# Summing several edge pairs of a span in one PSUM tile before a single add into the node accumulator (ordered path of the GNN kernel)

A Trainium2 kernel in Tile, reviewed for correctness before it was run.

## The reference

~~~python
import numpy as np
import jax
import jax.numpy as jnp
def _softmax(x, axis=-1):
    return jax.nn.softmax(x, axis=axis)
def _gelu(x):
    return jax.nn.gelu(x, approximate=True)
def _silu(x):
    return jax.nn.silu(x)
def _sigmoid(x):
    return jax.nn.sigmoid(x)
def _layernorm(x, axis=-1, eps=1e-05):
    m = jnp.mean(x, axis=axis, keepdims=True)
    v = jnp.var(x, axis=axis, keepdims=True)
    return (x - m) / jnp.sqrt(v + eps)
def _scatter_add(tgt, idx, src, axis=0):
    return tgt.at[idx].add(src)
def _segment_sum(src, seg, n):
    return jax.ops.segment_sum(src, seg, n)
kernel_name = 'mk_gnn_resnorm_d1_gnn_r16_c835c6'
def setup_inputs(seed: int=0):
    np.random.seed(seed)
    _w = jnp.asarray
    def _rec_inputs():
        import jax
        import jax.numpy as jnp
        _gk = jax.random.key(seed)
        x = -0.0006008 + 1.001 * jax.random.normal(jax.random.fold_in(_gk, 1), (6250, 256), jnp.float32)
        src = jax.random.randint(jax.random.fold_in(_gk, 2), (100000,), 0, 6250, jnp.int32)
        dst = jnp.minimum((6250 * jax.random.uniform(jax.random.fold_in(_gk, 3), (100000,)) ** 2.0).astype(jnp.int32), 99999)
        _o = jnp.argsort(dst, stable=True)
        src = src[_o]
        dst = dst[_o]
        edge_attr_32 = 0.000398968 + 1.00027 * jax.random.normal(jax.random.fold_in(_gk, 11), (100000, 32), jnp.float32)
        edge_type_3 = jax.random.randint(jax.random.fold_in(_gk, 13), (100000,), 0, 3, jnp.int32)
        return (x, src, dst, edge_attr_32, edge_type_3)
    x, src, dst, edge_attr_32, edge_type_3 = _rec_inputs()
    def _L0_gnn_setup():
        import jax, jax.numpy as jnp
        import numpy as np
        N_NODES = 625
        N_EDGES = 10000
        D = 256
        NUM_REL = 3
        NUM_DISTS = 32
        N_LAYERS = 3
        def _gcn_forward(x, edge_index, edge_type, edge_attr, weights, roots, biases, edge_w, edge_b):
            n = x.shape[0]
            src, dst = (edge_index[0], edge_index[1])
            ew = edge_attr @ edge_w + edge_b
            rel_masks = [(edge_type == i).astype(x.dtype) for i in range(NUM_REL)]
            inv_cnt = [1.0 / jnp.maximum(jax.ops.segment_sum(m, dst, num_segments=n), 1.0) for m in rel_masks]
            for l in range(N_LAYERS):
                residual = x
                msg = jax.nn.relu(x[src] * ew)
                out = jnp.zeros((n, D), dtype=x.dtype)
                for i in range(NUM_REL):
                    h = jax.ops.segment_sum(msg * rel_masks[i][:, None], dst, num_segments=n)
                    h = h * inv_cnt[i][:, None]
                    out = out + h @ weights[l, i]
                out = out + x @ roots[l] + biases[l]
                x = residual + jax.nn.relu(out)
            return x
        key = jax.random.key(seed)
        ks = jax.random.split(key, 12)
        s = 1.0 / np.sqrt(D)
        inp = {'x': jax.random.normal(ks[0], (N_NODES, D), dtype=jnp.float32), 'edge_index': jax.random.randint(ks[1], (2, N_EDGES), 0, N_NODES, dtype=jnp.int32), 'edge_type': jax.random.randint(ks[2], (N_EDGES,), 0, NUM_REL, dtype=jnp.int32), 'edge_attr': jax.random.normal(ks[3], (N_EDGES, NUM_DISTS), dtype=jnp.float32), 'weights': jax.random.normal(ks[4], (N_LAYERS, NUM_REL, D, D), dtype=jnp.float32) * s, 'roots': jax.random.normal(ks[5], (N_LAYERS, D, D), dtype=jnp.float32) * s, 'biases': jax.random.normal(ks[6], (N_LAYERS, D), dtype=jnp.float32) * 0.01, 'edge_w': jax.random.normal(ks[7], (NUM_DISTS, D), dtype=jnp.float32) * (1.0 / np.sqrt(NUM_DISTS)), 'edge_b': jax.random.normal(ks[8], (D,), dtype=jnp.float32) * 0.01}
        return inp
    _L0_gnn_all = _L0_gnn_setup()
    _L0_gnn_in = {k: v for k, v in _L0_gnn_all.items() if k in ('weights', 'roots', 'biases', 'edge_w', 'edge_b')}
    del _L0_gnn_all
    return {'x': x, 'src': src, 'dst': dst, 'edge_attr_32': edge_attr_32, 'edge_type_3': edge_type_3, 'L0_gnn_weights': _L0_gnn_in['weights'], 'L0_gnn_roots': _L0_gnn_in['roots'], 'L0_gnn_biases': _L0_gnn_in['biases'], 'L0_gnn_edge_w': _L0_gnn_in['edge_w'], 'L0_gnn_edge_b': _L0_gnn_in['edge_b']}
def reference(x, src, dst, edge_attr_32, edge_type_3, L0_gnn_weights, L0_gnn_roots, L0_gnn_biases, L0_gnn_edge_w, L0_gnn_edge_b):
    import jax
    import jax.numpy as jnp
    def _L0_gnn_ref(x, edge_index, edge_type, edge_attr, weights, roots, biases, edge_w, edge_b):
        import jax, jax.numpy as jnp
        import numpy as np
        N_NODES = 625
        N_EDGES = 10000
        D = 256
        NUM_REL = 3
        NUM_DISTS = 32
        N_LAYERS = 3
        def _gcn_forward(x, edge_index, edge_type, edge_attr, weights, roots, biases, edge_w, edge_b):
            n = x.shape[0]
            src, dst = (edge_index[0], edge_index[1])
            ew = edge_attr @ edge_w + edge_b
            rel_masks = [(edge_type == i).astype(x.dtype) for i in range(NUM_REL)]
            inv_cnt = [1.0 / jnp.maximum(jax.ops.segment_sum(m, dst, num_segments=n), 1.0) for m in rel_masks]
            for l in range(N_LAYERS):
                residual = x
                msg = jax.nn.relu(x[src] * ew)
                out = jnp.zeros((n, D), dtype=x.dtype)
                for i in range(NUM_REL):
                    h = jax.ops.segment_sum(msg * rel_masks[i][:, None], dst, num_segments=n)
                    h = h * inv_cnt[i][:, None]
                    out = out + h @ weights[l, i]
                out = out + x @ roots[l] + biases[l]
                x = residual + jax.nn.relu(out)
            return x
        return _gcn_forward(x, edge_index, edge_type, edge_attr, weights, roots, biases, edge_w, edge_b)
    edge_index = jnp.stack([src, dst])
    x = _layernorm(x + _L0_gnn_ref(x, edge_index, edge_type_3, edge_attr_32, L0_gnn_weights, L0_gnn_roots, L0_gnn_biases, L0_gnn_edge_w, L0_gnn_edge_b), axis=-1)
    return x
_drawn_inputs = setup_inputs
def setup_inputs(seed=0):
    import zlib
    import numpy as np
    out = dict(_drawn_inputs(seed))
    spreads = {}
    factors = {'L0_gnn_biases': 8.0, 'L0_gnn_edge_b': 8.0}
    for name, (base, spread) in spreads.items():
        noise = np.random.default_rng([zlib.crc32(name.encode()), seed]).standard_normal(out[name].shape)
        drawn = base * np.exp(spread * noise) if base else spread * noise
        out[name] = jnp.asarray(drawn.astype(out[name].dtype))
    for name, factor in factors.items():
        out[name] = (out[name] * factor).astype(out[name].dtype)
    return out
~~~

## The kernel before

This version passed the check below.

Parts that the change does not touch are left out, as marked.

~~~python
from contextlib import ExitStack
import concourse.bass as bass
import concourse.tile as tile
from concourse import mybir
from concourse.masks import make_identity
from concourse._compat import with_exitstack
F32 = mybir.dt.float32
BF = mybir.dt.bfloat16
I32 = mybir.dt.int32
AF = mybir.ActivationFunctionType
ALU = mybir.AluOpType
AX = mybir.AxisListType
PSUM = bass.MemoryType.PSUM
DRAM = bass.MemoryType.DRAM
EPS = 1e-5
def split_edges(n_edges):
    for p in range(128, 0, -1):
        if n_edges % p == 0:
            return p, n_edges // p
@with_exitstack
def general_path(
    ctx: ExitStack,
# ... lines 23 to 34 left out
):
    nc = tc.nc
    P = 128
    N, D = x.shape
    E, A = edge_attr.shape
    L, R = weights.shape[:2]
    NT = (N + P - 1) // P
    NP = NT * P
    K = R * NP
    HI = K // P
    NLAST = N - (NT - 1) * P
    EP, ET = split_edges(E)
    S = P - 1
    T = 4 * ((E // S + 1 + 3) // 4)
    ROWS = T * S + 1
    A1 = A + 1
    W = A + 3
    PAD = float(K + 1)
    DC = D // P
    NB = (R + 1) * DC
    const = ctx.enter_context(tc.tile_pool(name="const", bufs=1))
    dram = ctx.enter_context(tc.tile_pool(name="dram", bufs=1, space=DRAM))
    table = dram.tile([ROWS, W], F32, name="table")
    attr_t = dram.tile([A1, T * P], F32, name="attr_t")
    sums = dram.tile([K, D], F32, name="sums")
    x_mid = [dram.tile([N, D], F32, name=f"x_mid{l}") for l in range(L - 1)]
# ... lines 61 to 63 left out
    def after_all(ins, earlier):
        for e in earlier:
            tc.add_manual_dep(ins.ins, e.ins.name, mybir.DependencyInfo(
                mybir.DependencyClass.Sync, mybir.DependencyReason.DATA))
    ident = const.tile([P, P], F32, name="ident")
    make_identity(nc, ident)
    ident_b = const.tile([P, P], BF, name="ident_b")
    nc.vector.tensor_copy(ident_b, ident)
    iota_f = const.tile([P, P], F32, name="iota_f")
    nc.gpsimd.iota(iota_f, pattern=[[1, P]], base=0, channel_multiplier=0,
                   allow_small_or_imprecise_dtypes=True)
    rel = const.tile([P, P], F32, name="rel")
    nc.gpsimd.iota(rel, pattern=[[1, P]], base=0, channel_multiplier=-1,
                   allow_small_or_imprecise_dtypes=True)
    row_f = const.tile([P, 1], F32, name="row_f")
    nc.gpsimd.iota(row_f, pattern=[[1, 1]], base=0, channel_multiplier=1,
                   allow_small_or_imprecise_dtypes=True)
    before = const.tile([P, P], F32, name="before")
    nc.vector.tensor_scalar(before, rel, 0.0, None, op0=ALU.is_gt)
    after = const.tile([P, P], F32, name="after")
    nc.vector.tensor_scalar(after, rel, 0.0, None, op0=ALU.is_lt)
    shift = const.tile([P, P], F32, name="shift")
    nc.vector.tensor_scalar(shift, rel, 1.0, None, op0=ALU.is_equal)
    ones = const.tile([P, P], F32, name="ones")
    nc.vector.memset(ones, 1.0)
    b_sb = const.tile([1, L, D], F32, name="b_sb")
    nc.scalar.dma_start(b_sb, biases[None, :, :])
    ew_sb = const.tile([A1, D], F32, name="ew_sb")
    nc.scalar.dma_start(ew_sb[:A, :], edge_w)
    nc.scalar.dma_start(ew_sb[A:A1, :], edge_b[None, :])
    x0 = const.tile([P, NT, D], F32, name="x0")
# ... lines 95 to 99 left out
    inv = const.tile([P, HI], F32, name="inv")
    src_i = const.tile([P, T], I32, name="src_i")
    seg = const.tile([P, T], F32, name="seg")
    row_i = const.tile([P, T], I32, name="row_i")
    GA = 8
    with tc.tile_pool(name="keys", bufs=1) as keys, tc.tile_pool(name="hot", bufs=3) as hot, \
            tc.tile_pool(name="hist", bufs=1, space=PSUM) as hist_p:
        zero = keys.tile([P, 2048], F32, name="zero")
# ... lines 108 to 114 left out
        pad = keys.tile([P, W], F32, name="pad")
# ... lines 116 to 121 left out
        dst_i = keys.tile([EP, ET], I32, name="dst_i")
        nc.sync.dma_start(dst_i, dst.rearrange("(p t) -> p t", p=EP))
        typ_i = keys.tile([EP, ET], I32, name="typ_i")
        nc.sync.dma_start(typ_i, edge_type.rearrange("(p t) -> p t", p=EP))
        src_e = keys.tile([EP, ET], I32, name="src_e")
        nc.sync.dma_start(src_e, src.rearrange("(p t) -> p t", p=EP))
        lo_i = keys.tile([EP, ET], I32, name="lo_i")
        nc.vector.tensor_scalar(lo_i, dst_i, P - 1, None, op0=ALU.bitwise_and)
        hi_i = keys.tile([EP, ET], I32, name="hi_i")
        nc.vector.tensor_scalar(hi_i, dst_i, 7, None, op0=ALU.arith_shift_right)
        lo = keys.tile([EP, ET], BF, name="lo")
        nc.vector.tensor_copy(lo, lo_i)
        hi = keys.tile([EP, ET], BF, name="hi")
        nc.vector.scalar_tensor_tensor(hi, typ_i, float(NT), hi_i, op0=ALU.mult, op1=ALU.add)
        meta = keys.tile([EP, ET, 3], F32, name="meta")
        nc.vector.memset(meta[:, :, 0], 1.0)
        key = keys.tile([EP, ET], F32, name="key")
# ... lines 139 to 141 left out
        iota_b = keys.tile([P, HI if HI > P else P], BF, name="iota_b")
        nc.gpsimd.iota(iota_b, pattern=[[1, iota_b.shape[1]]], base=0, channel_multiplier=0,
                       allow_small_or_imprecise_dtypes=True)
        before_b = keys.tile([P, P], BF, name="before_b")
        nc.vector.tensor_copy(before_b, before)
        def one_hots(t0, g):
            oh_lo = hot.tile([EP, GA, P], BF, name="oh_lo")
            nc.vector.tensor_tensor(oh_lo[:, :g], iota_b[:EP, None, :P].to_broadcast([EP, g, P]),
                                    lo[:, t0:t0 + g, None].to_broadcast([EP, g, P]), op=ALU.is_equal)
            oh_hi = hot.tile([EP, GA, HI], BF, name="oh_hi")
# ... lines 152 to 154 left out
        count_p = hist_p.tile([P, HI], F32, name="count_p")
# ... lines 156 to 161 left out
        count = keys.tile([P, HI], F32, name="count")
        nc.vector.tensor_copy(count, count_p)
        least1 = keys.tile([P, HI], F32, name="least1")
        nc.vector.tensor_scalar(least1, count, 1.0, None, op0=ALU.max)
        nc.vector.reciprocal(inv, least1)
        run_a = keys.tile([P, HI], F32, name="run_a")
        run_b = keys.tile([P, HI], F32, name="run_b")
# ... lines 169 to 175 left out
        first_p = hist_p.tile([P, HI], F32, name="first_p")
        nc.tensor.matmul(first_p, before, count, start=True, stop=False)
        nc.tensor.matmul(first_p, ones, cur, start=False, stop=True)
        first = keys.tile([P, HI], F32, name="first")
        nc.vector.tensor_copy(first, first_p)
        used_p = hist_p.tile([P, HI], F32, name="used_p")
        nc.tensor.matmul(used_p, ident, first, start=True, stop=False, skip_group_check=True)
        place = keys.tile([EP, ET], F32, name="place")
        puts = []
        place_i = keys.tile([EP, ET], I32, name="place_i")
        with tc.tile_pool(name="rank", bufs=3) as rank, \
                tc.tile_pool(name="rank_p", bufs=2, space=PSUM) as rank_p:
            for t0 in range(0, ET, GA):
                g = min(GA, ET - t0)
                rec = rank.tile([EP, GA, W], F32, name="rec", bufs=4)
# ... lines 191 to 194 left out
                for h0 in range(0, g, 4):
                    h = min(4, g - h0)
                    row_p = rank_p.tile([P, 4, P], F32, name="row_p")
# ... lines 198 to 201 left out
                    lo_t = rank.tile([P, 4, P], F32, name="lo_t")
                    nc.vector.tensor_scalar(lo_t[:, :h, :EP], row_p[:, :h, :EP], row_f, None,
                                            op0=ALU.is_equal)
                    same = rank.tile([EP, 4, P], BF, name="same")
# ... lines 206 to 210 left out
                    for i0 in range(0, h, 2):
                        n = min(2, h - i0)
                        at_p = rank_p.tile([EP, 2, HI], F32, name="at_p")
                        for i in range(i0, i0 + n):
                            used = rank.tile([P, HI], F32, name="used", bufs=4)
# ... lines 216 to 223 left out
                        mine = rank.tile([EP, 2, HI], F32, name="mine")
# ... lines 225 to 235 left out
    with tc.tile_pool(name="prep1", bufs=1) as prep1, tc.tile_pool(name="prep", bufs=3) as prep, \
            tc.tile_pool(name="prep_p", bufs=2, space=PSUM) as prep_p:
        key1 = prep1.tile([P, T], F32, name="key1")
        for t0 in range(0, T, GA):
            g = min(GA, T - t0)
            rec = prep.tile([P, GA, W], F32, name="rec_s")
# ... lines 242 to 246 left out
            turned = prep.tile([A1, GA, P], F32, name="turned")
            for h0 in range(0, g, 4):
                h = min(4, g - h0)
                turn_p = prep_p.tile([A1, 4, P], F32, name="turn_p")
# ... lines 251 to 255 left out
        begins = prep1.tile([P, T, 2], F32, name="begins")
        for c0 in range(0, T, 512):
            c1 = min(T, c0 + 512)
            prev_p = prep_p.tile([P, 512], F32, name="prev_p")
# ... lines 260 to 262 left out
            seg_p = prep_p.tile([P, 512], F32, name="prev_p")
# ... lines 264 to 266 left out
        nowhere = prep1.tile([P, 1], F32, name="nowhere")
        nc.vector.tensor_scalar(nowhere, row_f, PAD, None, op0=ALU.add)
        minus = prep1.tile([P, 1], F32, name="minus")
        nc.vector.tensor_scalar(minus, nowhere, 1.0, -1.0, op0=ALU.add, op1=ALU.mult)
        done = prep1.tile([P, 1], F32, name="done")
        nc.vector.tensor_scalar(done, row_f, 0.0, None, op0=ALU.is_gt)
        for c0 in range(0, T, 200):
            c1 = min(T, c0 + 200)
            to_p = prep_p.tile([P, 200, 2], F32, name="to_p")
            for t0 in range(c0, c1, 4):
                h = min(4, c1 - t0)
                oh = prep.tile([P, 4, P], F32, name="oh_seg")
# ... lines 279 to 283 left out
            to = prep.tile([P, 200, 2], F32, name="to")
            nc.vector.tensor_copy(to[:, :c1 - c0], to_p[:, :c1 - c0])
            row_s = prep.tile([P, 200], F32, name="row_s")
# ... lines 287 to 290 left out
    state = ctx.enter_context(tc.tile_pool(name="state", bufs=1))
    x_sb = state.tile([P, NT, D], F32, name="x_sb")
    edge = ctx.enter_context(tc.tile_pool(name="edge", bufs=3))
    wpool = ctx.enter_context(tc.tile_pool(name="wpool", bufs=1))
    node = ctx.enter_context(tc.tile_pool(name="node", bufs=1))
    eps = const.tile([P, 1], F32, name="eps")
    nc.vector.memset(eps, EPS)
    def edge_phase(l, x_rows, readers):
        with tc.tile_pool(name=f"edge_p{l}", bufs=3, space=PSUM) as edge_p:
            last, puts = None, []
            for t0 in range(0, T, 2):
                if t0 % GA == 0:
                    g = min(GA, T - t0)
                    at = edge.tile([A1, GA, P], F32, name="at", bufs=2)
                    nc.sync.dma_start(at[:, :g, :].rearrange("a g p -> a (g p)"),
                                      attr_t[:, t0 * P:(t0 + g) * P])
                xs = edge.tile([P, 2, D], F32, name="xs", bufs=2)
                ew_p = edge_p.tile([P, 2, D], F32, name="ew_p")
# ... lines 309 to 314 left out
                oh = edge.tile([P, 2, P], F32, name="oh")
                nc.vector.tensor_tensor(oh, iota_f[:, None, :].to_broadcast([P, 2, P]),
                                        seg[:, t0:t0 + 2, None].to_broadcast([P, 2, P]), op=ALU.is_equal)
                prod = edge.tile([P, 2, D], F32, name="prod", bufs=2)
                nc.vector.tensor_mul(prod, ew_p, xs)
                msg = edge.tile([P, 2, D], F32, name="msg", bufs=2)
                nc.scalar.activation(msg, prod, AF.Relu)
                sum_p = edge_p.tile([P, 2, D], F32, name="sum_p")
# ... lines 323 to 329 left out
                res = edge.tile([P, 2, D], F32, name="res", bufs=2)
# ... lines 331 to 340 left out
    def load_weights(l):
        w_sb = wpool.tile([P, NB, D], F32, name="w_sb")
# ... lines 343 to 345 left out
    def node_phase(l, w_sb, x_in, x_out, puts):
        loads = []
        rows = sums.rearrange("(r c p) d -> c p r d", r=R, p=P)
        with tc.tile_pool(name=f"node_p{l}", bufs=2, space=PSUM) as node_p:
            for c in range(NT):
                n = P if c < NT - 1 else NLAST
                h = node.tile([P, R, D], F32, name="h", bufs=2)
                loads.append(nc.sync.dma_start(h, rows[c]))
                after_all(loads[-1], puts)
                hs = node.tile([P, R, D], F32, name="hs")
                nc.vector.tensor_mul(hs, h, inv[:, c::NT, None].to_broadcast([P, R, D]))
                t_p = node_p.tile([P, NB, P], F32, name="t_p")
# ... lines 358 to 361 left out
                t_s = node.tile([P, NB, P], F32, name="t_s")
                nc.scalar.activation(t_s[:, :NB // 2], t_p[:, :NB // 2], AF.Copy)
                nc.vector.tensor_copy(t_s[:, NB // 2:], t_p[:, NB // 2:])
                o_p = node_p.tile([P, D], F32, name="o_p")
# ... lines 366 to 373 left out
                y = node.tile([P, D], F32, name="y")
                nc.vector.tensor_add(y, x_sb[:, c, :], x0[:, c, :])
                stats = node.tile([P, nc.vector.BN_STATS_DIM], F32, name="stats")
                nc.vector.bn_stats(stats, y)
                mv = node.tile([P, nc.vector.BN_AGGR_DIM], F32, name="mv")
                nc.vector.bn_aggr(mv, stats)
                std = node.tile([P, 1], F32, name="std")
                nc.scalar.activation(std, mv[:, 1:2], AF.Sqrt, bias=eps)
                rstd = node.tile([P, 1], F32, name="rstd")
                nc.vector.reciprocal(rstd, std)
                o_s = node.tile([P, D], F32, name="o_s", bufs=2)
                nc.vector.tensor_scalar(o_s, y, mv[:, 0:1], rstd, op0=ALU.subtract, op1=ALU.mult)
                nc.sync.dma_start(out[c * P:c * P + n, :], o_s[:n, :])
        return loads
    readers = zeroed
    for l in range(L):
# ... lines 390 to 393 left out
def ordered_path(ctx, tc, x, attr_laid, A, weights, roots, biases, edge_w, edge_b, out, src, src_i, seg, place_i, consts, x_root,
                 first_rows, node_i):
    nc = tc.nc
    P = 128
    N, D = x.shape
    E = src.shape[0]
    L, R = weights.shape[:2]
    NT = (N + P - 1) // P
    T = (E + P - 1) // P
    T -= T % -2
    U = T // 2
    assert OCT * A == P
    DC = D // P
    WK = R * WIN
    AHEAD = 9
    order, _, moved, least, most = schedule(N, E, 1)
    reach = []
    for u, (lo, hi) in enumerate(zip(least, most)):
        if u < order[0]:
            reach.append((ASIDE + lo, ASIDE + hi))
        elif lo // RING == hi // RING:
            reach.append((lo % RING, hi % RING))
        else:
            reach.append((0, RING - 1))
    ident, ones, iota_w = consts
    dram = ctx.enter_context(tc.tile_pool(name="dram_o", bufs=1, space=DRAM))
    x_mid = [dram.tile([N, D], F32, name=f"x_mid{l}") for l in range(L - 1)]
    big = ctx.enter_context(tc.tile_pool(name="big", bufs=1))
    ew_sb = big.tile([P, D], F32, name="ew_sb")
    for j in range(OCT):
        nc.scalar.dma_start(ew_sb[j * A:(j + 1) * A, :], edge_w)
    bias = big.tile([P, 2, D], BF, name="bias")
    with tc.tile_pool(name="bias_s", bufs=1) as bias_s:
        left = bias_s.tile([P, D], F32, name="left")
        nc.scalar.dma_start(left, edge_b[None, :].to_broadcast([P, D]))
        row_i = bias_s.tile([P, 1], I32, name="row_i")
        nc.vector.tensor_copy(row_i, node_i)
        nc.vector.tensor_scalar(row_i, row_i, A - 1, None, op0=ALU.bitwise_and)
        row = bias_s.tile([P, 1], F32, name="row")
        nc.vector.tensor_copy(row, row_i)
        is_row = bias_s.tile([P, PARTS], F32, name="is_row")
        part = bias_s.tile([P, D], BF, name="part")
        rows_of = bias_s.tile([P, D], F32, name="rows_of")
        nc.vector.memset(rows_of, 0.0)
        for k in range(PARTS):
            nc.vector.tensor_scalar(is_row[:, k:k + 1], row, float(k), None, op0=ALU.is_equal)
            nc.vector.tensor_copy(part, left)
            nc.vector.tensor_sub(left, left, part)
            nc.vector.scalar_tensor_tensor(rows_of, part, is_row[:, k:k + 1], rows_of, op0=ALU.mult, op1=ALU.add)
        for i in range(2):
            nc.vector.tensor_copy(bias[:, i, :], rows_of)
    x_all = big.tile([P, NT, D], F32, name="x_all")
    acc = big.tile([P, DC + 1, R, ASIDE + 2 * P + WIN], F32, name="acc")
    inv = big.tile([P, NT, R], F32, name="inv")
    zero = big.tile([P, 1], F32, name="zero_o")
    nc.vector.memset(zero, 0.0)
    eps = big.tile([P, 1], F32, name="eps")
    nc.vector.memset(eps, EPS)
    full_ones = big.tile([P, P], BF, name="full_ones")
    nc.vector.memset(full_ones, 1.0)
    for c in range(DC + 1):
        if c < DC // 2:
            nc.vector.memset(acc[:, c], 0.0)
        else:
            nc.scalar.activation(acc[:, c].rearrange("p r n -> p (r n)"),
                                 zero.to_broadcast([P, R * (ASIDE + 2 * P + WIN)]), AF.Copy)
    nc.vector.memset(x_all[:, NT - 1, :], 0.0)
    for rows_of in x_mid:
        nc.scalar.dma_start(rows_of[:P, :], x_all[:, NT - 1, :])
    came = big.tile([P, 2 * FIRST, P], F32, name="came")
    came_i = came.bitcast(I32)
    edge = ctx.enter_context(tc.tile_pool(name="edge", bufs=2))
    rows = ctx.enter_context(tc.tile_pool(name="rows", bufs=ROWS))
    wpool = ctx.enter_context(tc.tile_pool(name="wpool", bufs=1))
    o_pool = ctx.enter_context(tc.tile_pool(name="o_p", bufs=1, space=PSUM))
    r_pool = ctx.enter_context(tc.tile_pool(name="r_p", bufs=1, space=PSUM))
    at_groups = list(dict.fromkeys(u // GROUP for u in order))
    def first_of(p, n):
        return p == 0 or order[p - 1] // n != order[p] // n
    def last_of(p, n):
        return p == U - 1 or order[p + 1] // n != order[p] // n
    def load_x(c0):
        n = min(6, NT - 1 - c0)
        if n > 0:
            nc.scalar.dma_start(x_all[:, c0:c0 + n, :], x[c0 * P:(c0 + n) * P, :].rearrange("(c p) d -> p c d", p=P))
# ... lines 479 to 481 left out
    def load_root(l):
        r_sb = wpool.tile([P, DC, D], F32, name="r_sb")
        nc.sync.dma_start(r_sb, roots[l].rearrange("(c p) e -> p c e", p=P))
        b_sb = wpool.tile([P, D], F32, name="b_sb")
        nc.sync.dma_start(b_sb, biases[l:l + 1, :].to_broadcast([P, D]))
        return r_sb, b_sb
    def load_at(g):
        at = edge.tile([P, GROUP // OCT, 2, P], F32, name="at", bufs=3)
        nc.sync.dma_start(at.rearrange("p o i e -> p (o i e)"), attr_laid[g])
        return at
    def find_came():
        e = 2 * P * order[0]
        nc.scalar.dma_start(came_i.rearrange("p t e -> p (t e)"),
                            src[e:e + 2 * FIRST * P][None, :].to_broadcast([P, 2 * FIRST * P]))
        for t in range(2 * FIRST):
            nc.vector.tensor_scalar(came[:, t, :], came_i[:, t, :], node_i[:, 0:1], None, op0=ALU.is_equal)
    def layer(l, r_sb, b_sb, ats, early, pools):
        h_pool = pools.enter_context(tc.tile_pool(name="h_p", bufs=2, space=PSUM))
        ew_pool = pools.enter_context(tc.tile_pool(name="ew_p", bufs=OCT, space=PSUM))
        starts = schedule(N, E, LAG)[1]
        moved = schedule(N, E, LAG)[2]
        x_rows = x if l == 0 else x_mid[l - 1]
        w_sb = wpool.tile([P, R * DC, D], F32, name="w_sb")
        CH = DC + 1 if l == 0 else DC
        xs, ew_ps, ohs, h_ps, o_ps, rs = {}, {}, {}, {}, {}, {}
        x0s, mvs, oh_bs, t_ss, places = {}, {}, {}, {}, []
        r_next, ats_next, early_next = (None, None), {}, {}
# ... lines 509 to 518 left out
        def make_ew(o):
            n = min(OCT, U - OCT * o)
            banks = [ew_pool.tile([P, 2, D], F32, name="ew_p") for _ in range(n)]
            for j in range(n):
                ew_ps[OCT * o + j] = banks[j]
                nc.tensor.matmul(banks[j].rearrange("p i d -> p (i d)"), full_ones[j * A:j * A + PARTS, :],
                                 bias[j * A:j * A + PARTS].rearrange("p i d -> p (i d)"), start=True, stop=False)
            for i in range(2):
                for j in range(n):
                    nc.tensor.matmul(banks[j][:, i, :], ats[OCT * o // GROUP][j * A:(j + 1) * A, o % (GROUP // OCT), i, :],
                                     ew_sb[j * A:(j + 1) * A, :], start=False, stop=(i == 1))
        def gather_early(p):
            u = order[p]
            if first_of(p, 2):
                early_next[u // 2] = room(rows, D)
            gather_pair(nc, early_next[u // 2], x_mid[l], src_i, u)
        def complete(q):
            for k in pairs_of(q):
                rest = (r_pool if k else o_pool).tile([P, 2, D], F32, name="r_p" if k else "o_p")
                for i in range(2):
                    nc.tensor.matmul(rest[:, i, :], came[:, 4 * q + 2 * k + i - 2 * order[0], :], x_all[:, 0, :],
                                     start=True, stop=True)
                nc.vector.tensor_add(xs[q][:, k], rest, xs[q][:, k])
        def weigh(q, pairs=None):
            pairs = pairs_of(q) if pairs is None else pairs
            for k in pairs:
                nc.vector.tensor_mul(xs[q][:, k], ew_ps[2 * q + k], xs[q][:, k])
            there = xs[q][:, pairs.start:pairs.stop]
            nc.scalar.activation(there, there, AF.Relu)
        def one_hot(q):
            ohs[q] = edge.tile([P, 4, WK], F32, name="oh", bufs=3)
# ... lines 550 to 553 left out
            if l == 0:
                oh_bs[q] = edge.tile([P, 4, WK], BF, name="oh_b", bufs=3)
                nc.scalar.activation(oh_bs[q][:, :n], ohs[q][:, :n], AF.Copy)
        def reduce(u):
            h_ps[u] = h_pool.tile([P, DC + 1, WK], F32, name="h_p")
            for d in range(CH):
                for i in range(2):
                    nc.tensor.matmul(h_ps[u][:, d, :],
                                     xs[u // 2][:, u % 2, i, d * P:(d + 1) * P] if d < DC else full_ones,
                                     (ohs if d < DC else oh_bs)[u // 2][:, u % 2 * 2 + i, :],
                                     start=(i == 0), stop=(i == 1))
        def add(u):
            if places[:1] != [u // 8]:
                u0 = u // 8 * 8
                _, loaded = nc.values_load_multi_w_load_instructions(
                    place_i[0:1, u0:min(u0 + 8, U)], engines=[mybir.EngineType.DVE], min_val=0,
                    max_val=ASIDE + 2 * P - 1, skip_runtime_bounds_check_because="it is a place in acc")
                places[:] = [u // 8, *loaded]
            place = nc.s_assert_within(places[1 + u % 8], *reach[u],
                                       skip_runtime_bounds_check_because="it is a place in acc")
            there = acc[:, :CH, :, bass.ds(place, WIN)]
            nc.vector.tensor_tensor(there, h_ps[u][:, :CH].rearrange("p c (r w) -> p c r w", r=R), there, op=ALU.add)
        def root_turn(c):
            rs[c] = r_pool.tile([P, 2, DC * P], F32, name="r_p")
            for d in range(DC):
                nc.tensor.transpose(rs[c][:, 0, d * P:(d + 1) * P], x_all[:, c, d * P:(d + 1) * P], ident)
        def root_turned(c):
            t_ss[c] = edge.tile([P, DC, P], F32, name="t_s", bufs=1)
            nc.scalar.activation(t_ss[c], rs[c][:, 0, :], AF.Copy)
        def root_mul(c):
            for d in range(DC):
                nc.tensor.matmul(rs[c][:, 1, :], t_ss[c][:, d, :], r_sb[:, d, :], start=(d == 0), stop=(d == DC - 1))
        def root_keep(c):
            nc.vector.tensor_add(x_root[:, at_root[c], :], rs[c][:, 1, :], b_sb)
            if l == L - 1:
                nc.vector.tensor_add(x_all[:, c, :], x_all[:, c, :], x0s[c])
        def node_mul(c, part):
            n = min(P, N - c * P)
            slot = slot_of(c)
            o_p = o_ps[c, part] = (r_pool if part and c < 2 else o_pool).tile(
                [P, 2, D], F32, name="r_p" if part and c < 2 else "o_p")
            for j, r in enumerate(((0,), (1, 2))[part]):
                for d in range(DC):
                    nc.tensor.matmul(o_p[:n, j, :], acc[:, d, r, slot:slot + n], w_sb[:, r * DC + d, :],
                                     start=(d == 0), stop=(d == DC - 1))
            if l == 0 and part == 0:
                for r in range(R):
                    nc.tensor.transpose(o_p[:n, 1, r:r + 1], acc[0:1, DC, r, slot:slot + n], ident[0:1, 0:1])
        def slot_of(c):
            return c % (RING // P) * P if c > 1 else ASIDE + c * P
        def move():
            there = acc[:, :CH, :, ASIDE + P:ASIDE + 2 * P]
            nc.vector.tensor_add(there, there, acc[:, :CH, :, P:2 * P])
        def wrap():
            nc.vector.tensor_add(acc[:, :CH, :, :WIN], acc[:, :CH, :, :WIN], acc[:, :CH, :, RING:ASIDE])
        def clear(slot):
            nc.scalar.activation(acc[:, :CH, :, slot:slot + P],
# ... lines 611 to 614 left out
        def node_end(c, part):
# ... lines 616 to 629 left out
            stats = edge.tile([P, nc.vector.BN_STATS_DIM], F32, name="stats")
            nc.vector.bn_stats(stats[:n], x_all[:n, c, :])
            mv = mvs[c] = edge.tile([P, nc.vector.BN_AGGR_DIM + 1], F32, name="mv")
# ... lines 633 to 643 left out
        def load_x0(c):
            n = min(P, N - c * P)
            x0s[c] = edge.tile([P, D], F32, name="x0", bufs=2)
# ... lines 647 to 650 left out
        turns_of = [node_at[s] for s in sorted(node_at)]
        at_root = {c: (j + 2 * FIRST) % ROOTS for j, c in enumerate(turns_of)}
        root_at = {}
        for j, c in enumerate(turns_of):
            step = max(3 + int((U - 110) * (1 - (1 - j / NT) ** 0.5)), max(root_at, default=-1) + 4)
            if j >= ROOTS:
                step = max(step, starts[turns_of[j - ROOTS]] + 4)
            assert step + 5 <= starts[c]
            root_at[step] = c
        for it in range(-11, max(starts) + 7):
            def pair(k):
                return order[it + k] if 0 <= it + k < U else None
            if pair(AHEAD) is not None:
                gather(pair(AHEAD))
            if l < L - 1 and 0 <= it + AHEAD - U < FIRST:
                gather_early(it + AHEAD - U)
            if l == 0 and it == 20:
                find_came()
            if pair(AHEAD) is not None and pair(AHEAD) // GROUP not in ats:
                ats[pair(AHEAD) // GROUP] = load_at(pair(AHEAD) // GROUP)
            if l == 0 and it >= -4 and (it + 4) % 20 == 0 and (it + 4) // 20 * 6 < NT - 1:
                load_x((it + 4) // 20 * 6)
            if it == 10:
                nc.sync.dma_start(w_sb, weights[l].rearrange("r (c p) e -> p (r c) e", p=P))
            if l == L - 1 and it + 2 in root_at:
                load_x0(root_at[it + 2])
            if l < L - 1 and it == U - 10:
                r_next = load_root(l + 1)
            if l < L - 1 and U - 10 <= it < U - 8:
                ats_next[at_groups[it - U + 10]] = load_at(at_groups[it - U + 10])
            if pair(0) is not None:
                reduce(pair(0))
            if pair(4) is not None and first_of(it + 4, OCT):
                make_ew(pair(4) // OCT)
            if pair(-LAG) is not None:
                add(pair(-LAG))
            if pair(3) is not None and first_of(it + 3, 2):
                if l > 0 and it + 3 < FIRST:
                    complete(pair(3) // 2)
                if pair(3) // 2 != order[-1] // 2:
                    weigh(pair(3) // 2)
            if pair(3) is not None and pair(3) // 2 == order[-1] // 2:
                weigh(pair(3) // 2, range(pair(3) % 2, pair(3) % 2 + 1))
            if it in root_at:
                root_turn(root_at[it])
# ... lines 696 to 703 left out
            if it - 2 == moved:
                clear(P)
            if it + 1 in node_at and slot_of(node_at[it + 1]) == 0:
                wrap()
            if it in node_at:
# ... lines 709 to 713 left out
            if it - 3 in node_at:
                node_end(node_at[it - 3], 1)
                clear(slot_of(node_at[it - 3]))
            if it - 4 in node_at and l == L - 1:
                deviate(node_at[it - 4])
            if it - 5 in node_at and l == L - 1:
                norm(node_at[it - 5])
            if pair(2) is not None and first_of(it + 2, 2):
                one_hot(pair(2) // 2)
        return (*r_next, ats_next, early_next)
    with tc.manual_schedule():
        state = (*load_root(0), {}, first_rows)
# ... lines 726 to 728 left out
WIN = 40
RING = 1024
ASIDE = RING + WIN
ROOTS = 24
GROUP = 8
ROWS = 8
LAG = 1
OCT = 4
PARTS = 3
FIRST = 6
ASTRAY = 1024
def schedule(N, E, lag):
    P = 128
    U = -(-E // (2 * P))
    NT = -(-N // P)
    done = []
    for c in range(NT):
        edges = E * min(1.0, (P * (c + 1) / N) ** 0.5)
        done.append(U if c == NT - 1 else min(U, -(-int(edges) // (2 * P)) + 4))
    K = -(-done[0] // GROUP) * GROUP
    order = list(range(K, U)) + list(range(K - 1, -1, -1))
    moved = done[1] - K + lag
    starts = [0] * NT
    step = moved
    for c in range(2, NT):
        step = starts[c] = max(done[c] - K + lag + 1, step + 4)
    whole = U - int(0.55 * K)
    starts[1] = max(whole + lag, step + 4)
    starts[0] = max(U + lag - 1, starts[1] + 4)
    node = lambda e: int(N * min(1.0, max(0.0, e / E)) ** 2)
    least = [node(2 * P * u - ASTRAY) for u in range(U)]
    most = [node(2 * P * u + ASTRAY) for u in range(U)]
    for p, u in enumerate(order, lag):
        if u >= K:
            assert all(p <= starts[c] or least[u] >= P * (c + 1) for c in range(2, NT))
            assert p <= moved or least[u] >= 2 * P
            assert all(p < starts[c] or least[u] >= P * c for c in range(8, NT, 8))
            for b in range(RING // P + 1, (most[u] + WIN - 1) // P + 1):
                assert (moved + 2 if b - RING // P == 1 else starts[b - RING // P] + 3) < p
        else:
            assert most[u] <= 2 * P and (p <= starts[1] or most[u] + WIN <= P)
    return order, starts, moved, least, most
def room(rows, D):
    return rows.tile([128, 2, 2, D], F32, name="xs", bufs=ROWS)
# ... lines 773 to 778 left out
def kernel_body(ctx, tc, x, src, dst, edge_attr, edge_type, weights, roots, biases, edge_w,
                            edge_b, attr_laid, src_laid, dst_laid, type_laid, out):
    nc = tc.nc
    P = 128
    N, D = x.shape
    E = src.shape[0]
    NT = (N + P - 1) // P
    TC = src_laid.shape[1]
    T = (E + P - 1) // P
    T -= T % -2
    U = T // 2
    WK = 3 * WIN
    K = schedule(N, E, 1)[0][0]
    keep = ctx.enter_context(tc.tile_pool(name="keep", bufs=1))
    ident = keep.tile([P, P], F32, name="ident_o")
    make_identity(nc, ident)
    ones = keep.tile([1, P], F32, name="ones_o")
    nc.vector.memset(ones, 1.0)
    iota_w = keep.tile([P, WK], F32, name="iota_w")
    nc.gpsimd.iota(iota_w, pattern=[[1, WK]], base=0, channel_multiplier=0,
                   allow_small_or_imprecise_dtypes=True)
    node_i = keep.tile([P, 1], F32, name="node_i")
    nc.gpsimd.iota(node_i, pattern=[[0, 1]], base=0, channel_multiplier=1, allow_small_or_imprecise_dtypes=True)
    src_i = keep.tile([P, TC], I32, name="src_io")
    seg = keep.tile([P, TC], F32, name="seg_o")
    place_i = keep.tile([1, U], I32, name="place_i")
    flag = keep.tile([1, 1], I32, name="flag")
    x_root = keep.tile([P, ROOTS, D], F32, name="x_root")
    with tc.tile_pool(name="look", bufs=1) as look, tc.tile_pool(name="look_p", bufs=2, space=PSUM) as look_p, \
            tc.manual_schedule():
        nc.sync.dma_start(src_i, src_laid)
        dst_raw = look.tile([P, TC], I32, name="dst_raw")
        nc.scalar.dma_start(dst_raw, dst_laid)
        typ_raw = look.tile([P, TC], I32, name="typ_raw")
        nc.sync.dma_start(typ_raw, type_laid)
        limits = look.tile([1, 2, U], F32, name="limits")
        nc.gpsimd.iota(limits, pattern=[[2 * ASTRAY, 2], [2 * P, U]], base=-ASTRAY, channel_multiplier=0,
                       allow_small_or_imprecise_dtypes=True)
        ends = look.tile([P, 4], F32, name="ends")
        nc.vector.memset(ends, 0.0)
        base_i = look.tile([1, U + 1], I32, name="base_i")
        nc.vector.memset(base_i, 0)
        nc.vector.tensor_scalar(limits, limits, 0.0, float(E), op0=ALU.max, op1=ALU.min)
        nc.vector.scalar_tensor_tensor(limits, limits, N / E ** 2, limits, op0=ALU.mult, op1=ALU.mult)
        first_rows = {}
        for u in schedule(N, E, 1)[0][:FIRST]:
            if u // 2 not in first_rows:
                j = 4 * len(first_rows)
                first_rows[u // 2] = x_root[:, j:j + 4, :].rearrange("p (k i) d -> p k i d", k=2)
            gather_pair(nc, first_rows[u // 2], x, src_i, u)
        dst_t = look.tile([P, TC], F32, name="dst_t")
        nc.vector.tensor_copy(dst_t, dst_raw)
        base = look.tile([1, U], F32, name="base")
        nc.vector.tensor_scalar(base, dst_t[0:1, 0:2 * U:2], float(N - 1), 0.0, op0=ALU.min, op1=ALU.max)
        base_p = look_p.tile([P, 512], F32, name="base_p", bufs=1)
        nc.tensor.matmul(base_p[:, :U], ones, base, start=True, stop=True)
        nc.vector.tensor_sub(limits[:, 0, :], limits[:, 0, :], base)
        nc.vector.scalar_tensor_tensor(limits[:, 1, :], base, 0.01, limits[:, 1, :], op0=ALU.add, op1=ALU.subtract)
        astray = look.tile([1, 1], F32, name="astray")
        nc.vector.tensor_reduce(astray, limits, AX.XY, ALU.max)
        off = look.tile([P, TC], F32, name="off")
        nc.vector.tensor_tensor(off[:, :2 * U].rearrange("p (u i) -> p u i", i=2),
                                dst_t[:, :2 * U].rearrange("p (u i) -> p u i", i=2),
                                base_p[:, :U, None].to_broadcast([P, U, 2]), op=ALU.subtract)
        tiles, last = divmod(E, P)
        nc.vector.tensor_reduce(ends[:, 0:1], off[:, :tiles], AX.X, ALU.max)
        nc.vector.tensor_reduce(ends[:, 2:3], off[:, :tiles], AX.X, ALU.min)
        if last:
            nc.vector.tensor_copy(ends[:last, 3:4], off[:last, tiles:tiles + 1])
            nc.vector.tensor_copy(ends[:last, 1:2], ends[:last, 3:4])
            nc.vector.tensor_tensor(ends[:last, 2:3], ends[:last, 2:3], ends[:last, 3:4], op=ALU.min)
        beyond = look.tile([P, 1], F32, name="beyond")
        nc.vector.tensor_tensor(beyond, ends[:, 0:1], ends[:, 1:2], op=ALU.max)
        nc.vector.tensor_scalar(beyond, beyond, float(1 - WIN), None, op0=ALU.add)
        nc.vector.scalar_tensor_tensor(beyond, ends[:, 2:3], -1.0, beyond, op0=ALU.mult, op1=ALU.max)
        beyond_p = look_p.tile([1, P], F32, name="beyond_p", bufs=1)
        nc.tensor.transpose(beyond_p, beyond, ident)
        worst = look.tile([1, 1], F32, name="worst")
        nc.vector.tensor_reduce(worst, beyond_p, AX.X, ALU.max)
        nc.vector.tensor_tensor(worst, worst, astray, op=ALU.max)
        nc.vector.tensor_scalar(flag, worst, 0.0, None, op0=ALU.is_gt)
        typ_t = look.tile([P, TC], F32, name="typ_t")
        nc.vector.tensor_copy(typ_t, typ_raw)
        nc.vector.tensor_copy(base_i[:, :U], base)
        ring_i = look.tile([1, U + 1], I32, name="ring_i")
        nc.vector.tensor_scalar(ring_i, base_i, RING - 1, None, op0=ALU.bitwise_and)
        ring = look.tile([1, U + 1], F32, name="ring")
        nc.vector.tensor_copy(ring, ring_i)
        nc.vector.tensor_scalar(ring[:, :K], base[:, :K], float(ASIDE), None, op0=ALU.add)
        nc.vector.tensor_copy(place_i, ring[:, :U])
        nc.vector.scalar_tensor_tensor(seg[:, :2 * U], typ_t[:, :2 * U], float(WIN), off[:, :2 * U],
                                       op0=ALU.mult, op1=ALU.add)
    unordered = nc.values_load(flag[0:1, 0:1], min_val=0, max_val=1)
    with tc.If(unordered == 0):
        ordered_path(tc, x, attr_laid, edge_attr.shape[1], weights, roots, biases, edge_w, edge_b, out, src, src_i, seg, place_i,
                     (ident, ones, iota_w), x_root, first_rows, node_i)
    with tc.If(unordered > 0):
        general_path(tc, x, src, dst, edge_attr, edge_type, weights, roots, biases, edge_w, edge_b, out)
_INS = ['x', 'src', 'dst', 'edge_attr_32', 'edge_type_3', 'L0_gnn_weights', 'L0_gnn_roots',
        'L0_gnn_biases', 'L0_gnn_edge_w', 'L0_gnn_edge_b']
def laid_out(inputs):
    import numpy as _np
    P = 128
    attr = _np.asarray(inputs["edge_attr_32"])
    E, A = attr.shape
    U = -(-E // (2 * P))
    G = -(-U // GROUP)
    rows = _np.zeros((G * GROUP * 2 * P, A), attr.dtype)
    rows[:E] = attr
    laid = rows.reshape(G, GROUP // OCT, OCT, 2, P, A).transpose(0, 2, 5, 1, 3, 4)
    out = {"attr_laid": _np.ascontiguousarray(laid).reshape(G, OCT * A, 2 * GROUP // OCT * P)}
    for name, pad in (("src", 0), ("dst", 0), ("edge_type_3", 1000)):
        a = _np.full(U * 2 * P, pad, _np.asarray(inputs[name]).dtype)
        a[:E] = inputs[name]
        out[name + "_laid"] = _np.ascontiguousarray(a.reshape(2 * U, P).T)
    return out
def kernel(**inputs):
    import numpy as _np
# ... lines 897 to 902 left out
    for name in _INS:
        a = _np.ascontiguousarray(inputs[name])
        arrays[f"in_{name}_dram"] = a
        args.append(nc.dram_tensor(f"in_{name}_dram", a.shape, _mybir.dt.from_np(a.dtype),
                                   kind="ExternalInput").ap())
    for name, a in laid_out(inputs).items():
        arrays[f"in_{name}_dram"] = a
        args.append(nc.dram_tensor(f"in_{name}_dram", a.shape, _mybir.dt.from_np(a.dtype),
                                   kind="ExternalInput").ap())
    shape = tuple(inputs["x"].shape)
    args.append(nc.dram_tensor("out_0_dram", shape, _mybir.dt.float32, kind="ExternalOutput").ap())
# ... lines 914 to 918 left out
~~~

## The change

In the ordered path, each pair of edge tiles was reduced into its own PSUM tile and then added by the Vector engine into `acc`. The change groups consecutive pairs whose destinations fit one 40-node window into spans (`spans_of`). All pairs of a span share one base, so their matmuls can accumulate in the same `h_p` tile, and only the closing pair triggers the Vector add. The schedule, its assertions and the node start steps are rounded to span ends. This cuts the number of wide PSUM-to-SBUF adds for the first half of the edges, where destinations are dense.

~~~diff
--- before.py
+++ after.py
@@ -406,8 +406,10 @@
     DC = D // P
     WK = R * WIN
     AHEAD = 9
     order, _, moved, least, most = schedule(N, E, 1)
+    spans = spans_of(N, E)
+    span_of = {u: s for s in spans for u in range(*s)}
     reach = []
     for u, (lo, hi) in enumerate(zip(least, most)):
         if u < order[0]:
             reach.append((ASIDE + lo, ASIDE + hi))
@@ -471,8 +473,14 @@
     def first_of(p, n):
         return p == 0 or order[p - 1] // n != order[p] // n
     def last_of(p, n):
         return p == U - 1 or order[p + 1] // n != order[p] // n
+    def opens(u):
+        p = order.index(u)
+        return p == 0 or span_of[order[p - 1]] != span_of[u]
+    def closes(u):
+        p = order.index(u)
+        return p == U - 1 or span_of[order[p + 1]] != span_of[u]
     def load_x(c0):
         n = min(6, NT - 1 - c0)
         if n > 0:
             nc.scalar.dma_start(x_all[:, c0:c0 + n, :], x[c0 * P:(c0 + n) * P, :].rearrange("(c p) d -> p c d", p=P))
@@ -554,16 +562,19 @@
             if l == 0:
                 oh_bs[q] = edge.tile([P, 4, WK], BF, name="oh_b", bufs=3)
                 nc.scalar.activation(oh_bs[q][:, :n], ohs[q][:, :n], AF.Copy)
         def reduce(u):
-            h_ps[u] = h_pool.tile([P, DC + 1, WK], F32, name="h_p")
+            span = span_of[u]
+            if opens(u):
+                h_ps[span] = h_pool.tile([P, DC + 1, WK], F32, name="h_p")
             for d in range(CH):
                 for i in range(2):
-                    nc.tensor.matmul(h_ps[u][:, d, :],
+                    nc.tensor.matmul(h_ps[span][:, d, :],
                                      xs[u // 2][:, u % 2, i, d * P:(d + 1) * P] if d < DC else full_ones,
                                      (ohs if d < DC else oh_bs)[u // 2][:, u % 2 * 2 + i, :],
-                                     start=(i == 0), stop=(i == 1))
-        def add(u):
+                                     start=(i == 0 and opens(u)), stop=(i == 1 and closes(u)), skip_group_check=True)
+        def add(span):
+            u = span[0]
             if places[:1] != [u // 8]:
                 u0 = u // 8 * 8
                 _, loaded = nc.values_load_multi_w_load_instructions(
                     place_i[0:1, u0:min(u0 + 8, U)], engines=[mybir.EngineType.DVE], min_val=0,
@@ -571,9 +582,9 @@
                 places[:] = [u // 8, *loaded]
             place = nc.s_assert_within(places[1 + u % 8], *reach[u],
                                        skip_runtime_bounds_check_because="it is a place in acc")
             there = acc[:, :CH, :, bass.ds(place, WIN)]
-            nc.vector.tensor_tensor(there, h_ps[u][:, :CH].rearrange("p c (r w) -> p c r w", r=R), there, op=ALU.add)
+            nc.vector.tensor_tensor(there, h_ps[span][:, :CH].rearrange("p c (r w) -> p c r w", r=R), there, op=ALU.add)
         def root_turn(c):
             rs[c] = r_pool.tile([P, 2, DC * P], F32, name="r_p")
             for d in range(DC):
                 nc.tensor.transpose(rs[c][:, 0, d * P:(d + 1) * P], x_all[:, c, d * P:(d + 1) * P], ident)
@@ -681,10 +692,10 @@
             if pair(0) is not None:
                 reduce(pair(0))
             if pair(4) is not None and first_of(it + 4, OCT):
                 make_ew(pair(4) // OCT)
-            if pair(-LAG) is not None:
-                add(pair(-LAG))
+            if pair(-LAG) is not None and closes(pair(-LAG)):
+                add(span_of[pair(-LAG)])
             if pair(3) is not None and first_of(it + 3, 2):
                 if l > 0 and it + 3 < FIRST:
                     complete(pair(3) // 2)
                 if pair(3) // 2 != order[-1] // 2:
@@ -736,17 +747,41 @@
 OCT = 4
 PARTS = 3
 FIRST = 6
 ASTRAY = 1024
+def spans_of(N, E):
+    P = 128
+    U = -(-E // (2 * P))
+    K = first_pairs(N, E)
+    node = lambda e: N * min(1.0, e / E) ** 2
+    spans, u = [], 0
+    while u < U:
+        v = u + 1
+        while v < U and v != K:
+            wide = node(2 * P * (v + 1)) - node(2 * P * u)
+            if wide + 2 + 3 * wide / (2 * P * (v + 1 - u)) ** 0.5 > WIN:
+                break
+            v += 1
+        spans.append((u, v))
+        u = v
+    return spans
+def first_pairs(N, E):
+    P = 128
+    U = -(-E // (2 * P))
+    done = min(U, -(-int(E * min(1.0, (P / N) ** 0.5)) // (2 * P)) + 4)
+    return -(-done // GROUP) * GROUP
 def schedule(N, E, lag):
     P = 128
     U = -(-E // (2 * P))
     NT = -(-N // P)
     done = []
     for c in range(NT):
         edges = E * min(1.0, (P * (c + 1) / N) ** 0.5)
         done.append(U if c == NT - 1 else min(U, -(-int(edges) // (2 * P)) + 4))
-    K = -(-done[0] // GROUP) * GROUP
+    K = first_pairs(N, E)
+    spans = spans_of(N, E)
+    for c in range(NT):
+        done[c] = next(v for _, v in spans if v >= done[c])
     order = list(range(K, U)) + list(range(K - 1, -1, -1))
     moved = done[1] - K + lag
     starts = [0] * NT
     step = moved
@@ -757,9 +792,10 @@
     starts[0] = max(U + lag - 1, starts[1] + 4)
     node = lambda e: int(N * min(1.0, max(0.0, e / E)) ** 2)
     least = [node(2 * P * u - ASTRAY) for u in range(U)]
     most = [node(2 * P * u + ASTRAY) for u in range(U)]
-    for p, u in enumerate(order, lag):
+    for u, v in spans:
+        p = max(order.index(u), order.index(v - 1)) + lag
         if u >= K:
             assert all(p <= starts[c] or least[u] >= P * (c + 1) for c in range(2, NT))
             assert p <= moved or least[u] >= 2 * P
             assert all(p < starts[c] or least[u] >= P * c for c in range(8, NT, 8))
@@ -829,10 +865,15 @@
         dst_t = look.tile([P, TC], F32, name="dst_t")
         nc.vector.tensor_copy(dst_t, dst_raw)
         base = look.tile([1, U], F32, name="base")
         nc.vector.tensor_scalar(base, dst_t[0:1, 0:2 * U:2], float(N - 1), 0.0, op0=ALU.min, op1=ALU.max)
+        base_g = look.tile([1, U], F32, name="base_g")
+        nc.vector.tensor_copy(base_g, base)
+        for u, v in spans_of(N, E):
+            if v > u + 1:
+                nc.vector.tensor_copy(base_g[:, u + 1:v], base[:, u:u + 1].to_broadcast([1, v - u - 1]))
         base_p = look_p.tile([P, 512], F32, name="base_p", bufs=1)
-        nc.tensor.matmul(base_p[:, :U], ones, base, start=True, stop=True)
+        nc.tensor.matmul(base_p[:, :U], ones, base_g, start=True, stop=True)
         nc.vector.tensor_sub(limits[:, 0, :], limits[:, 0, :], base)
         nc.vector.scalar_tensor_tensor(limits[:, 1, :], base, 0.01, limits[:, 1, :], op0=ALU.add, op1=ALU.subtract)
         astray = look.tile([1, 1], F32, name="astray")
         nc.vector.tensor_reduce(astray, limits, AX.XY, ALU.max)
@@ -858,14 +899,14 @@
         nc.vector.tensor_tensor(worst, worst, astray, op=ALU.max)
         nc.vector.tensor_scalar(flag, worst, 0.0, None, op0=ALU.is_gt)
         typ_t = look.tile([P, TC], F32, name="typ_t")
         nc.vector.tensor_copy(typ_t, typ_raw)
-        nc.vector.tensor_copy(base_i[:, :U], base)
+        nc.vector.tensor_copy(base_i[:, :U], base_g)
         ring_i = look.tile([1, U + 1], I32, name="ring_i")
         nc.vector.tensor_scalar(ring_i, base_i, RING - 1, None, op0=ALU.bitwise_and)
         ring = look.tile([1, U + 1], F32, name="ring")
         nc.vector.tensor_copy(ring, ring_i)
-        nc.vector.tensor_scalar(ring[:, :K], base[:, :K], float(ASIDE), None, op0=ALU.add)
+        nc.vector.tensor_scalar(ring[:, :K], base_g[:, :K], float(ASIDE), None, op0=ALU.add)
         nc.vector.tensor_copy(place_i, ring[:, :U])
         nc.vector.scalar_tensor_tensor(seg[:, :2 * U], typ_t[:, :2 * U], float(WIN), off[:, :2 * U],
                                        op0=ALU.mult, op1=ALU.add)
     unordered = nc.values_load(flag[0:1, 0:1], min_val=0, max_val=1)
~~~

## The check

The check is the build for the chip, then a run in the instruction-level simulator with its race detector on. The run must end, and the outputs must be finite and agree with the reference within bounds. The ways it can end:

A. it passes
B. a data race: two accesses to the same memory (SBUF, PSUM or DRAM) that nothing orders, a PSUM bank conflict among them
C. a semaphore race: a wait that different increments can meet, or an increment or clear that is not ordered with a wait and can change what the wait sees
D. deadlock or hang: instructions wait on each other for ever, whether the build finds the cycle, the simulator stops, or the run times out
E. NaN or inf turns up in an output or on the way
F. wrong values: finite, but they differ from the reference by more than the check allows
G. a read of memory that was never written or still holds another tile's data, or an access out of bounds
H. the build refuses the kernel: no space, an operand or instruction that the hardware rules do not allow, or a check of the builder such as low-precision accumulation
I. the chip stops the program with an error

## The review, before the run

**Real sizes.** N=6250 and E=100000 give U=391 and K=64. A pair u covers about 0.04096·(2u+1) nodes. `spans_of` yields (0,29), (29,41), (41,50), (50,58), (58,64), (64,70), (70,75), (75,80), (80,85) and so on. Two-pair spans continue to about u=203, and singles follow. About half of the pairs therefore take the new path.

**Least trusted: the start flags in `reduce`.**
- `h_p` is `[P, DC + 1, WK]` F32, which is 3·120·4 = 1440 bytes. All `d` sections share one 2 KiB bank.
- The flag is `start=(i == 0 and opens(u))`, so the opening pair issues one start per `d`.
- The Trainium skill's PSUM page says a starting matmul clears the written-bits of the whole bank in the quadrants it touches. The data stay, and a later matmul without start overwrites wherever the bit is clear.

Trace of layer 0 (CH=3), opening pair:
1. d=0 starts, and its second matmul accumulates.
2. d=1 starts and clears the bits of d=0.
3. d=2 starts and clears the bits of d=0 and d=1.

Only d=2 still has its bits. The next pair's `d=0, i=0` matmul has no start and finds clear bits, so it overwrites the opening pair's sum. The same happens for d=1. Pairs from the third on accumulate correctly.

Every multi-pair span thus loses its opening pair for all 256 features in layer 0, and for features 0–127 in layers 1 and 2 (CH=2). The counts (d=2) survive, so the divisor stays right while the sum is short.

The old code also started per `d`, but each section finished before the next one started. `skip_group_check=True` removes the complaint about overlapping groups and does not change the bits. `make_ew` is safe by contrast, because one start covers its whole bank.

**Size of the error.** Span (0,29) is visited downwards, so pair 28 opens it, with edges 7168–7423. Node 33 owns roughly edges 7266–7376, so its whole message sum vanishes in layer 0. Across about 55 such spans, some 600–700 nodes lose most of their messages. The values stay finite but are far off on those rows.

`flag` selects `general_path` if an offset from `base_g` reaches 40; a negative offset, which the sorted `dst` rules out, or a base outside `limits`, a test that the change leaves alone, sets it too. The three-sigma margin plus 2 leaves an offset of 40 very unlikely, so the ordered path runs.

**Checked and found safe.**
- Slots: `h_pool` has `bufs=2`. With LAG=1, `reduce` opens the next tile while `add` drains the closed one, so at most two are live.
- Ordering: `add` reads after the closing pair's matmuls through the tile dependency, and PE order covers accumulation inside the span. No new race or wait cycle appears.
- Span edges: `v != K` breaks spans at K, so U-1 followed by K-1 is always a span change. The downward walk opens at v-1 and closes at span[0].
- Place: `add` uses `u = span[0]`, whose `base_g` equals `base`. `reach[u]` holds, and 1023+40 stays below `ASIDE`=1064.
- `seg` and place agree: `off` uses `base_p` from `base_g`, and `place_i` also comes from `base_g`.
- Schedule assertions: `done[1]` becomes 85 and `moved` 22; least[85] is 268, at least 256. Span (29,41) is added at step 362, after `starts[1]`=357, but most[29]+40 = 84 fits in 128. Ring reuse has slack: starts[40]+3 = 303 against 320 for block 48.
- `root_at`: starts only move later, and its own assertion keeps a wide margin.
- Unwritten reads: `base_g` is copied in full first, and `add` reads only `:CH` sections.
- Space: one more `[1, U]` row in `look` costs about 1.5 KiB per partition.
- Numerics: fp32 sums are merely regrouped.

The remaining doubt is whether the simulator clears bits per bank or only on the elements written. Following the written-bits as the chip does means per bank.

Chances: A 12%, B 1%, C 0.5%, D 1.5%, E 0.5%, F 81%, G 1%, H 2%, I 0.5%.

Forecast: F

## The result

The version gave wrong values.

~~~text
output 0 (6250, 256): relative error 1.471e-01 (under 2e-2 is asked for); farthest at (1615, 209): -0.6687565445899963 for 1.7587831020355225
~~~

## The repair

A later version passed the same check. Against the failing version:

~~~diff
--- before.py
+++ after.py
@@ -565,19 +565,19 @@
         def reduce(u):
             span = span_of[u]
             if opens(u):
                 h_ps[span] = h_pool.tile([P, DC + 1, WK], F32, name="h_p")
             for d in range(CH):
                 for i in range(2):
                     nc.tensor.matmul(h_ps[span][:, d, :],
                                      xs[u // 2][:, u % 2, i, d * P:(d + 1) * P] if d < DC else full_ones,
                                      (ohs if d < DC else oh_bs)[u // 2][:, u % 2 * 2 + i, :],
-                                     start=(i == 0 and opens(u)), stop=(i == 1 and closes(u)), skip_group_check=True)
+                                     start=(i == 0 and d == 0 and opens(u)), stop=(i == 1 and closes(u)), skip_group_check=True)
         def add(span):
             u = span[0]
             if places[:1] != [u // 8]:
                 u0 = u // 8 * 8
                 _, loaded = nc.values_load_multi_w_load_instructions(
                     place_i[0:1, u0:min(u0 + 8, U)], engines=[mybir.EngineType.DVE], min_val=0,
                     max_val=ASIDE + 2 * P - 1, skip_runtime_bounds_check_because="it is a place in acc")
                 places[:] = [u // 8, *loaded]
             place = nc.s_assert_within(places[1 + u % 8], *reach[u],
~~~

## Why

**The fault.** `reduce` issues one starting matmul for each `d` of the opening pair of a span:

`start=(i == 0 and opens(u)), stop=(i == 1 and closes(u)), skip_group_check=True`

The `d` sections are columns of one tile, `h_p` of `[P, DC + 1, WK]` F32. With `DC` = 2 and `WK` = 120 that is 1440 bytes, which fits one 2 KiB bank. The Trainium skill's page "PSUM — Partial Sum Buffer" says a starting matmul clears the written-bits of the whole bank on the quadrants it writes and leaves the data. These outputs cover all 128 partitions, so each start clears the bits of every section.

**Order of events in layer 0 (`CH` = 3), for the opening pair:**
1. `d` = 0 starts with `i` = 0, then adds `i` = 1. Its sum is right.
2. `d` = 1 starts and clears the bits of `d` = 0.
3. `d` = 2 starts and clears the bits of `d` = 0 and `d` = 1.

The second pair's `d` = 0, `i` = 0 matmul has no start. It finds clear bits, overwrites the opening pair's sum and sets the bits again. `d` = 1 goes the same way. Only `d` = 2, the counts, keeps the opening pair, so the divisor is right and the message sum is short. In layers 1 and 2 `CH` is 2, so only `d` = 0 is lost. Later pairs of a span add correctly.

The old code also started once per `d`, but both matmuls of a section ran before the next section started, and no section was written again.

**Size.** By the formulas in `spans_of`, 58 spans hold more than one pair, and their opening pairs cover about 650 of the 6250 nodes. Messages missing on about a tenth of the rows fit finite values and a relative error of 1.471e-01. Later layers read the damaged rows again through `x[src]`, so other rows are touched too.

**The repair.** One term does it: `start=(i == 0 and d == 0 and opens(u))`. A single start per span clears the bank once. The opening pair's first matmuls for `d` = 1 and `d` = 2 then find clear bits and overwrite whatever an earlier tile left. Everything after adds. This cures the fault: it changes which products are summed, and that version passed. It relies on `d` = 0 being issued first, which `for d in range(CH)` gives.

The rest of the change stands unaltered in the passing version: `spans_of`, the rounding of `done`, `base_g`, `add` per span and the `stop` flag. `skip_group_check=True` also stays. It was not the fault, but by its name it asks for the groups not to be checked. Whether that check would have refused the failing form is not run.

**Not settled.** By the nominal curve, row 1615 has its edges near 50833, in pair 198. By the same formulas that is the closing pair of span (197, 199). The drawn edges may lie about 160 earlier, in pair 197, or the error may come through `x[src]`; no output shown says which. Column 209 does not tell which `d` was lost, because `weights` mix all the features.

## On a chip

Yes: on trn2 the same sums would be lost and the outputs would be wrong, with no error raised. This rests on the skill's PSUM page, which reports whole-bank clearing of the written-bits as measured on silicon and says only a comparison against a reference catches it. The kernel was not run on a chip here.

## The review in hindsight

The review named the cause and the letter. The deciding step was computing that `h_p` takes 1440 bytes, so all `d` sections share one bank, and then following the written-bits through the opening pair: "The next pair's `d=0, i=0` matmul has no start and finds clear bits, so it overwrites the opening pair's sum."

Comparing with the old code was also sound. The same starts were harmless while each section was finished before the next one began. It was likewise right that `skip_group_check=True` does not change the bits: the flag stays in the version that passed. Whether it silenced a complaint was not run.

The doubt it left open, whether the simulator clears per bank or only on the elements written, is closed by the repair: removing the starts for `d` > 0 was enough to pass.

The line that values are "far off on those rows" is right but does not mention other rows. Layers 1 and 2 gather damaged rows through `x[src]`, so the error also reaches nodes outside the opening pairs. The worst row, 1615, belongs nominally to a closing pair, so the damage need not end with the rows of the opening pairs.

## What to carry to other kernels

When accumulation in PSUM is stretched over more loop trips, list every section that shares the bank and count the starting matmuls on it between the first write and the read. Starts that were harmless while each section finished in turn destroy sums once the sections stay open together. The repair here keeps the start on the first matmul issued in the bank and lets the other columns overwrite through their clear bits. Before copying it, check that this first matmul is issued before the others, that it writes every 32-partition quadrant the others write, and that the sections use disjoint columns. Treat a flag that skips the group check as a reason to trace the written-bits by hand.
